# Reordering the gating stage of the output projection on the vector engine: all skip-and-scale products of a group first, then all gate products

A Trainium2 kernel in raw Bass, reviewed for correctness before it was run.

## The reference

~~~python
import numpy as np
import jax
import jax.numpy as jnp
def _softmax(x, axis=-1):
    return jax.nn.softmax(x, axis=axis)
def _gelu(x):
    return jax.nn.gelu(x, approximate=True)
def _silu(x):
    return jax.nn.silu(x)
def _sigmoid(x):
    return jax.nn.sigmoid(x)
def _layernorm(x, axis=-1, eps=1e-05):
    m = jnp.mean(x, axis=axis, keepdims=True)
    v = jnp.var(x, axis=axis, keepdims=True)
    return (x - m) / jnp.sqrt(v + eps)
def _scatter_add(tgt, idx, src, axis=0):
    return tgt.at[idx].add(src)
def _segment_sum(src, seg, n):
    return jax.ops.segment_sum(src, seg, n)
kernel_name = 'mk_cond_resid_d4_seqx_r4_2d7332'
def setup_inputs(seed: int=0):
    np.random.seed(seed)
    _w = jnp.asarray
    def _rec_inputs():
        import jax
        import jax.numpy as jnp
        _rk = jax.random.key(seed)
        x = 7.22e-05 + 1 * jax.random.normal(jax.random.fold_in(_rk, 1), (64, 64, 256), jnp.float32)
        _lenS = 64 - jax.random.randint(jax.random.fold_in(_rk, 7), (64,), 0, max(1, 64 // 4) + 1, jnp.int32)
        _lenS2 = 64 - jax.random.randint(jax.random.fold_in(_rk, 8), (64,), 0, max(1, 64 // 4) + 1, jnp.int32)
        cond_2048 = 0.997298 + 0.498944 * jax.random.normal(jax.random.fold_in(_rk, 11), (64, 512), jnp.float32)
        return (x, cond_2048)
    x, cond_2048 = _rec_inputs()
    def _L0_cond_setup():
        import jax, jax.numpy as jnp
        import numpy as np
        EPS_IN = 1e-05
        EPS_DM = 1e-08
        def _dcoef(weight, style):
            return jax.lax.rsqrt(jnp.einsum('oi,bi->bo', jnp.square(weight), jnp.square(style)) + EPS_DM)
        key = jax.random.key(seed)
        ks = jax.random.split(key, 7)
        B, S, H = (8, 256, 256)
        lim = 1.0 / np.sqrt(H)
        u = lambda k, shp: jax.random.uniform(k, shp, jnp.float32, -lim, lim)
        return {'x': jax.random.normal(ks[0], (B, S, H), jnp.float32), 'q_weight': u(ks[1], (H, H)), 'k_weight': u(ks[2], (H, H)), 'v_weight': u(ks[3], (H, H)), 'w_weight': u(ks[4], (H, H)), 'u_weight': u(ks[5], (H, H)), 'styles': jax.random.normal(ks[6], (B, 2 * H), jnp.float32) * 0.5 + 1.0, 'num_heads': 16}
    _L0_cond_all = _L0_cond_setup()
    _L0_cond_in = {k: v for k, v in _L0_cond_all.items() if k in ('q_weight', 'k_weight', 'v_weight', 'w_weight', 'u_weight')}
    del _L0_cond_all
    def _L1_cond_setup():
        import jax, jax.numpy as jnp
        import numpy as np
        EPS_IN = 1e-05
        EPS_DM = 1e-08
        def _dcoef(weight, style):
            return jax.lax.rsqrt(jnp.einsum('oi,bi->bo', jnp.square(weight), jnp.square(style)) + EPS_DM)
        key = jax.random.key(seed)
        ks = jax.random.split(key, 7)
        B, S, H = (8, 256, 256)
        lim = 1.0 / np.sqrt(H)
        u = lambda k, shp: jax.random.uniform(k, shp, jnp.float32, -lim, lim)
        return {'x': jax.random.normal(ks[0], (B, S, H), jnp.float32), 'q_weight': u(ks[1], (H, H)), 'k_weight': u(ks[2], (H, H)), 'v_weight': u(ks[3], (H, H)), 'w_weight': u(ks[4], (H, H)), 'u_weight': u(ks[5], (H, H)), 'styles': jax.random.normal(ks[6], (B, 2 * H), jnp.float32) * 0.5 + 1.0, 'num_heads': 16}
    _L1_cond_all = _L1_cond_setup()
    _L1_cond_in = {k: v for k, v in _L1_cond_all.items() if k in ('q_weight', 'k_weight', 'v_weight', 'w_weight', 'u_weight')}
    del _L1_cond_all
    def _L2_cond_setup():
        import jax, jax.numpy as jnp
        import numpy as np
        B, S, D_MODEL, D_INNER, D_STATE = (4, 1024, 256, 512, 16)
        key = jax.random.key(seed)
        ks = jax.random.split(key, 12)
        inp = {'x': jax.random.normal(ks[0], (B, S, D_MODEL), jnp.float32), 't_emb': jax.random.normal(ks[1], (B, D_INNER), jnp.float32), 'W_in': jax.random.normal(ks[2], (2 * D_INNER, D_MODEL), jnp.float32) * 0.02, 'W_conv': jax.random.normal(ks[3], (D_INNER, 1, 4), jnp.float32) * 0.1, 'b_conv': jnp.zeros((D_INNER,), jnp.float32), 'ln_g': jnp.ones((D_INNER,), jnp.float32), 'ln_b': jnp.zeros((D_INNER,), jnp.float32), 'W_xproj': jax.random.normal(ks[4], (3 * D_STATE, D_INNER), jnp.float32) * 0.02, 'W_dt': jax.random.normal(ks[5], (D_STATE, D_STATE), jnp.float32) * 0.01, 'b_dt': jax.random.uniform(ks[6], (D_STATE,), jnp.float32) * 0.1, 'A_log': jax.random.normal(ks[7], (D_STATE,), jnp.float32) * 0.1, 'D': jnp.ones((D_INNER,), jnp.float32) * 0.1, 'W_out': jax.random.normal(ks[8], (D_MODEL, D_INNER), jnp.float32) * 0.02}
        return inp
    _L2_cond_all = _L2_cond_setup()
    _L2_cond_in = {k: v for k, v in _L2_cond_all.items() if k in ('W_in', 'W_conv', 'b_conv', 'ln_g', 'ln_b', 'W_xproj', 'W_dt', 'b_dt', 'A_log', 'D', 'W_out')}
    del _L2_cond_all
    def _L3_cond_setup():
        import jax, jax.numpy as jnp
        import numpy as np
        B, S, D_MODEL, D_INNER, D_STATE = (4, 1024, 256, 512, 16)
        key = jax.random.key(seed)
        ks = jax.random.split(key, 12)
        inp = {'x': jax.random.normal(ks[0], (B, S, D_MODEL), jnp.float32), 't_emb': jax.random.normal(ks[1], (B, D_INNER), jnp.float32), 'W_in': jax.random.normal(ks[2], (2 * D_INNER, D_MODEL), jnp.float32) * 0.02, 'W_conv': jax.random.normal(ks[3], (D_INNER, 1, 4), jnp.float32) * 0.1, 'b_conv': jnp.zeros((D_INNER,), jnp.float32), 'ln_g': jnp.ones((D_INNER,), jnp.float32), 'ln_b': jnp.zeros((D_INNER,), jnp.float32), 'W_xproj': jax.random.normal(ks[4], (3 * D_STATE, D_INNER), jnp.float32) * 0.02, 'W_dt': jax.random.normal(ks[5], (D_STATE, D_STATE), jnp.float32) * 0.01, 'b_dt': jax.random.uniform(ks[6], (D_STATE,), jnp.float32) * 0.1, 'A_log': jax.random.normal(ks[7], (D_STATE,), jnp.float32) * 0.1, 'D': jnp.ones((D_INNER,), jnp.float32) * 0.1, 'W_out': jax.random.normal(ks[8], (D_MODEL, D_INNER), jnp.float32) * 0.02}
        return inp
    _L3_cond_all = _L3_cond_setup()
    _L3_cond_in = {k: v for k, v in _L3_cond_all.items() if k in ('W_in', 'W_conv', 'b_conv', 'ln_g', 'ln_b', 'W_xproj', 'W_dt', 'b_dt', 'A_log', 'D', 'W_out')}
    del _L3_cond_all
    return {'x': x, 'cond_2048': cond_2048, 'L0_cond_q_weight': _L0_cond_in['q_weight'], 'L0_cond_k_weight': _L0_cond_in['k_weight'], 'L0_cond_v_weight': _L0_cond_in['v_weight'], 'L0_cond_w_weight': _L0_cond_in['w_weight'], 'L0_cond_u_weight': _L0_cond_in['u_weight'], 'L1_cond_q_weight': _L1_cond_in['q_weight'], 'L1_cond_k_weight': _L1_cond_in['k_weight'], 'L1_cond_v_weight': _L1_cond_in['v_weight'], 'L1_cond_w_weight': _L1_cond_in['w_weight'], 'L1_cond_u_weight': _L1_cond_in['u_weight'], 'L2_cond_W_in': _L2_cond_in['W_in'], 'L2_cond_W_conv': _L2_cond_in['W_conv'], 'L2_cond_b_conv': _L2_cond_in['b_conv'], 'L2_cond_ln_g': _L2_cond_in['ln_g'], 'L2_cond_ln_b': _L2_cond_in['ln_b'], 'L2_cond_W_xproj': _L2_cond_in['W_xproj'], 'L2_cond_W_dt': _L2_cond_in['W_dt'], 'L2_cond_b_dt': _L2_cond_in['b_dt'], 'L2_cond_A_log': _L2_cond_in['A_log'], 'L2_cond_D': _L2_cond_in['D'], 'L2_cond_W_out': _L2_cond_in['W_out'], 'L3_cond_W_in': _L3_cond_in['W_in'], 'L3_cond_W_conv': _L3_cond_in['W_conv'], 'L3_cond_b_conv': _L3_cond_in['b_conv'], 'L3_cond_ln_g': _L3_cond_in['ln_g'], 'L3_cond_ln_b': _L3_cond_in['ln_b'], 'L3_cond_W_xproj': _L3_cond_in['W_xproj'], 'L3_cond_W_dt': _L3_cond_in['W_dt'], 'L3_cond_b_dt': _L3_cond_in['b_dt'], 'L3_cond_A_log': _L3_cond_in['A_log'], 'L3_cond_D': _L3_cond_in['D'], 'L3_cond_W_out': _L3_cond_in['W_out']}
def reference(x, cond_2048, L0_cond_q_weight, L0_cond_k_weight, L0_cond_v_weight, L0_cond_w_weight, L0_cond_u_weight, L1_cond_q_weight, L1_cond_k_weight, L1_cond_v_weight, L1_cond_w_weight, L1_cond_u_weight, L2_cond_W_in, L2_cond_W_conv, L2_cond_b_conv, L2_cond_ln_g, L2_cond_ln_b, L2_cond_W_xproj, L2_cond_W_dt, L2_cond_b_dt, L2_cond_A_log, L2_cond_D, L2_cond_W_out, L3_cond_W_in, L3_cond_W_conv, L3_cond_b_conv, L3_cond_ln_g, L3_cond_ln_b, L3_cond_W_xproj, L3_cond_W_dt, L3_cond_b_dt, L3_cond_A_log, L3_cond_D, L3_cond_W_out):
    import jax
    import jax.numpy as jnp
    def _L0_cond_ref(x, q_weight, k_weight, v_weight, w_weight, u_weight, styles, num_heads):
        import jax, jax.numpy as jnp
        import numpy as np
        EPS_IN = 1e-05
        EPS_DM = 1e-08
        def _dcoef(weight, style):
            return jax.lax.rsqrt(jnp.einsum('oi,bi->bo', jnp.square(weight), jnp.square(style)) + EPS_DM)
        B, S, H = x.shape
        nh = num_heads
        d = H // nh
        scale = jnp.asarray(d, x.dtype) ** (-0.5)
        s1 = styles[:, :H]
        s2 = styles[:, H:]
        x = x * s1[:, None, :]
        mu = jnp.mean(x, axis=-1, keepdims=True)
        var = jnp.mean(jnp.square(x - mu), axis=-1, keepdims=True)
        x = (x - mu) * jax.lax.rsqrt(var + EPS_IN)
        q_dc = _dcoef(q_weight, s1)
        k_dc = _dcoef(k_weight, s1)
        v_dc = _dcoef(v_weight, s1)
        w_dc = _dcoef(w_weight, s2)
        u_dc = _dcoef(u_weight, s2)
        def heads(t):
            return t.reshape(B, S, nh, d).transpose(0, 2, 1, 3)
        q = heads(jnp.einsum('bsh,oh->bso', x, q_weight) * q_dc[:, None, :])
        k = heads(jnp.einsum('bsh,oh->bso', x, k_weight) * k_dc[:, None, :])
        v_flat = jnp.einsum('bsh,oh->bso', x, v_weight) * v_dc[:, None, :] * s2[:, None, :]
        skip = v_flat
        v = heads(v_flat)
        attn = jnp.einsum('bhqd,bhkd->bhqk', q, k) * scale
        attn = jax.nn.softmax(attn, axis=-1)
        out = jnp.einsum('bhqk,bhkd->bhqd', attn, v).transpose(0, 2, 1, 3).reshape(B, S, H)
        out = jnp.einsum('bsh,oh->bso', out, w_weight) * w_dc[:, None, :]
        skip = jnp.einsum('bsh,oh->bso', skip, u_weight) * u_dc[:, None, :]
        return out + skip
    def _L1_cond_ref(x, q_weight, k_weight, v_weight, w_weight, u_weight, styles, num_heads):
        import jax, jax.numpy as jnp
        import numpy as np
        EPS_IN = 1e-05
        EPS_DM = 1e-08
        def _dcoef(weight, style):
            return jax.lax.rsqrt(jnp.einsum('oi,bi->bo', jnp.square(weight), jnp.square(style)) + EPS_DM)
        B, S, H = x.shape
        nh = num_heads
        d = H // nh
        scale = jnp.asarray(d, x.dtype) ** (-0.5)
        s1 = styles[:, :H]
        s2 = styles[:, H:]
        x = x * s1[:, None, :]
        mu = jnp.mean(x, axis=-1, keepdims=True)
        var = jnp.mean(jnp.square(x - mu), axis=-1, keepdims=True)
        x = (x - mu) * jax.lax.rsqrt(var + EPS_IN)
        q_dc = _dcoef(q_weight, s1)
        k_dc = _dcoef(k_weight, s1)
        v_dc = _dcoef(v_weight, s1)
        w_dc = _dcoef(w_weight, s2)
        u_dc = _dcoef(u_weight, s2)
        def heads(t):
            return t.reshape(B, S, nh, d).transpose(0, 2, 1, 3)
        q = heads(jnp.einsum('bsh,oh->bso', x, q_weight) * q_dc[:, None, :])
        k = heads(jnp.einsum('bsh,oh->bso', x, k_weight) * k_dc[:, None, :])
        v_flat = jnp.einsum('bsh,oh->bso', x, v_weight) * v_dc[:, None, :] * s2[:, None, :]
        skip = v_flat
        v = heads(v_flat)
        attn = jnp.einsum('bhqd,bhkd->bhqk', q, k) * scale
        attn = jax.nn.softmax(attn, axis=-1)
        out = jnp.einsum('bhqk,bhkd->bhqd', attn, v).transpose(0, 2, 1, 3).reshape(B, S, H)
        out = jnp.einsum('bsh,oh->bso', out, w_weight) * w_dc[:, None, :]
        skip = jnp.einsum('bsh,oh->bso', skip, u_weight) * u_dc[:, None, :]
        return out + skip
    def _L2_cond_ref(x, t_emb, W_in, W_conv, b_conv, ln_g, ln_b, W_xproj, W_dt, b_dt, A_log, D, W_out):
        import jax, jax.numpy as jnp
        import numpy as np
        B, S, D_MODEL, D_INNER, D_STATE = (4, 1024, 256, 512, 16)
        d_inner = W_conv.shape[0]
        d_state = A_log.shape[0]
        xr, gate = jnp.split(x @ W_in.T, 2, axis=-1)
        xr = xr + t_emb[:, None, :]
        xc = jax.lax.conv_general_dilated(xr.transpose(0, 2, 1), W_conv, (1,), [(3, 0)], feature_group_count=d_inner, dimension_numbers=('NCH', 'OIH', 'NCH')) + b_conv[None, :, None]
        xc = jax.nn.silu(xc).transpose(0, 2, 1)
        mu = xc.mean(-1, keepdims=True)
        var = xc.var(-1, keepdims=True)
        xn = (xc - mu) / jnp.sqrt(var + 1e-05) * ln_g + ln_b
        Bm, Cm, dt = jnp.split(xn @ W_xproj.T, 3, axis=-1)
        dt = jnp.tanh(dt @ W_dt.T + b_dt) * 0.01
        A = -jnp.tanh(A_log)
        Ad = 1.0 + dt * A
        Bd = Bm * jnp.minimum(jnp.linalg.norm(xn, axis=-1, keepdims=True), 1.0)
        h0 = jnp.zeros((xn.shape[0], d_state, d_inner), xn.dtype)
        def step(h, inputs):
            ad, bd, xt, ct = inputs
            h = jnp.clip(h * ad[:, :, None] + bd[:, :, None] * xt[:, None, :], -10.0, 10.0)
            yt = jnp.einsum('bd,bdh->bh', ct, h)
            return (h, yt)
        _, ys = jax.lax.scan(step, h0, (Ad.transpose(1, 0, 2), Bd.transpose(1, 0, 2), xn.transpose(1, 0, 2), Cm.transpose(1, 0, 2)))
        y = ys.transpose(1, 0, 2) + D * xn
        return y * jax.nn.silu(gate) @ W_out.T
    def _L3_cond_ref(x, t_emb, W_in, W_conv, b_conv, ln_g, ln_b, W_xproj, W_dt, b_dt, A_log, D, W_out):
        import jax, jax.numpy as jnp
        import numpy as np
        B, S, D_MODEL, D_INNER, D_STATE = (4, 1024, 256, 512, 16)
        d_inner = W_conv.shape[0]
        d_state = A_log.shape[0]
        xr, gate = jnp.split(x @ W_in.T, 2, axis=-1)
        xr = xr + t_emb[:, None, :]
        xc = jax.lax.conv_general_dilated(xr.transpose(0, 2, 1), W_conv, (1,), [(3, 0)], feature_group_count=d_inner, dimension_numbers=('NCH', 'OIH', 'NCH')) + b_conv[None, :, None]
        xc = jax.nn.silu(xc).transpose(0, 2, 1)
        mu = xc.mean(-1, keepdims=True)
        var = xc.var(-1, keepdims=True)
        xn = (xc - mu) / jnp.sqrt(var + 1e-05) * ln_g + ln_b
        Bm, Cm, dt = jnp.split(xn @ W_xproj.T, 3, axis=-1)
        dt = jnp.tanh(dt @ W_dt.T + b_dt) * 0.01
        A = -jnp.tanh(A_log)
        Ad = 1.0 + dt * A
        Bd = Bm * jnp.minimum(jnp.linalg.norm(xn, axis=-1, keepdims=True), 1.0)
        h0 = jnp.zeros((xn.shape[0], d_state, d_inner), xn.dtype)
        def step(h, inputs):
            ad, bd, xt, ct = inputs
            h = jnp.clip(h * ad[:, :, None] + bd[:, :, None] * xt[:, None, :], -10.0, 10.0)
            yt = jnp.einsum('bd,bdh->bh', ct, h)
            return (h, yt)
        _, ys = jax.lax.scan(step, h0, (Ad.transpose(1, 0, 2), Bd.transpose(1, 0, 2), xn.transpose(1, 0, 2), Cm.transpose(1, 0, 2)))
        y = ys.transpose(1, 0, 2) + D * xn
        return y * jax.nn.silu(gate) @ W_out.T
    x = x + _L0_cond_ref(x, L0_cond_q_weight, L0_cond_k_weight, L0_cond_v_weight, L0_cond_w_weight, L0_cond_u_weight, cond_2048, 16)
    x = x + _L1_cond_ref(x, L1_cond_q_weight, L1_cond_k_weight, L1_cond_v_weight, L1_cond_w_weight, L1_cond_u_weight, cond_2048, 16)
    x = x + _L2_cond_ref(x, cond_2048, L2_cond_W_in, L2_cond_W_conv, L2_cond_b_conv, L2_cond_ln_g, L2_cond_ln_b, L2_cond_W_xproj, L2_cond_W_dt, L2_cond_b_dt, L2_cond_A_log, L2_cond_D, L2_cond_W_out)
    x = x + _L3_cond_ref(x, cond_2048, L3_cond_W_in, L3_cond_W_conv, L3_cond_b_conv, L3_cond_ln_g, L3_cond_ln_b, L3_cond_W_xproj, L3_cond_W_dt, L3_cond_b_dt, L3_cond_A_log, L3_cond_D, L3_cond_W_out)
    return x
_drawn_inputs = setup_inputs
def setup_inputs(seed=0):
    import zlib
    import numpy as np
    out = dict(_drawn_inputs(seed))
    spreads = {'L2_cond_b_conv': (0.0, 0.1),
     'L2_cond_ln_g': (1.0, 0.2),
     'L2_cond_ln_b': (0.0, 0.1),
     'L2_cond_D': (0.10000000149011612, 0.6),
     'L3_cond_b_conv': (0.0, 0.1),
     'L3_cond_ln_g': (1.0, 0.2),
     'L3_cond_ln_b': (0.0, 0.1),
     'L3_cond_D': (0.10000000149011612, 0.6)}
    factors = {'L2_cond_W_dt': 64.0,
     'L2_cond_b_dt': 64.0,
     'L2_cond_A_log': 34.325,
     'L3_cond_W_dt': 64.0,
     'L3_cond_b_dt': 61.369,
     'L3_cond_A_log': 28.627}
    for name, (base, spread) in spreads.items():
        noise = np.random.default_rng([zlib.crc32(name.encode()), seed]).standard_normal(out[name].shape)
        drawn = base * np.exp(spread * noise) if base else spread * noise
        out[name] = jnp.asarray(drawn.astype(out[name].dtype))
    for name, factor in factors.items():
        out[name] = (out[name] * factor).astype(out[name].dtype)
    return out
~~~

## The kernel before

This version passed the check below.

Parts that the change does not touch are left out, as marked.

~~~python
import math
import numpy as np
import concourse.bass as bass
from concourse import mybir
from contextlib import ExitStack
B, S, H, DI, N = 64, 64, 256, 512, 16
HEADS = 16
HD = H // HEADS
P = 128
GB = P // N
G = B // GB
TOK = GB * S
HC, DC = H // P, DI // P
TT = TOK // P
LAYERS = 2
QW = 4
PASSES = G // QW
CH = 4
CHUNKS = S // CH
PARTS = 3
SPREAD = 4
XROWS = SPREAD * PARTS * GB
CROW = XROWS
KROWS = CROW + 1
LANE = 32
XB, XT = 4, 2
HALVES = S // XT
STRIP = (2 * CH - 1) * GB
MID = (CH - 1) * GB
NB = N + 1
CLIP = 10.0
EPS_IN, EPS_DM = 1e-5, 1e-8
TABLES = PARTS * PARTS + 2 * QW
SSM_LOADS = 6
LN_EXP_SET, SILU_TANH_SET = 6, 18
LEAST = 1e-18
GAP = 704
TAIL = 3
YB = 4
def cond_resid_kernel(nc, xT, condT, attw, win, wconv, chan, wxp, wdt, dtv, wout, dskip,
                      ident_d, spread_d, fold_d, masks_d, rowmask_d, ones_x, out):
    f32, bf16 = mybir.dt.float32, mybir.dt.bfloat16
    ALU, ACT, AX = mybir.AluOpType, mybir.ActivationFunctionType, mybir.AxisListType
    ds = bass.ds
    def scratch(name, shape, dt):
        return nc.dram_tensor(name, shape, dt, kind="Internal").ap()
# ... lines 47 to 54 left out
    with es:
        es.enter_context(nc.allow_non_contiguous_dma(reason="a few short columns for each group"))
        def sem(name):
            return es.enter_context(nc.semaphore(name))
        def sb(name, shape, dt=f32, where=None):
            return (where or es).enter_context(nc.sbuf_tensor(name, shape, dt))
        PS = es.enter_context(nc.psum_tensor("PS", [P, 8, 512], f32))
        X = sb("X", [P, G, HC, TOK])
# ... lines 63 to 170 left out
        R = sb("R", [P, QW, DI], where=scan)
# ... lines 172 to 237 left out
        AT = LAYERS * G
        USED, READY, KEPT, W0 = 16, 20, 2, 32
        Y_STORES = PASSES * (CHUNKS // 2) * 16
        TV_STORES = 2 * PARTS
        PICK = 4 * 16
        XQ = PARTS * 16
# ... lines 244 to 1416 left out
        def _(v):
# ... lines 1418 to 1667 left out
            for l in range(LAYERS):
# ... lines 1669 to 1681 left out
                                           op0=ALU.mult, op1=ALU.add).then_inc(rem_r, 1)
                def mean_rows(n):
                    v.wait_ge(mid_r, n * 2 + (2 * AT + 1))
                    v.scalar_tensor_tensor(out=rows3[:, :], in0=middle[:, :], scalar=below[1], in1=remain[:, :],
                                           op0=ALU.mult, op1=ALU.add).then_inc(row_r, 1)
                def std_rest(n):
                    v.wait_ge(hi_r, n * 2 + (2 * AT + 2))
                    v.scalar_tensor_tensor(out=remain[:, :], in0=high[:, :], scalar=below[0], in1=zr[:, :],
                                           op0=ALU.mult, op1=ALU.add).then_inc(rem_r, 1)
                def std_rows(n):
                    v.wait_ge(mid_r, n * 2 + (2 * AT + 2))
                    v.scalar_tensor_tensor(out=rows3[:, :], in0=middle[:, :], scalar=below[1], in1=remain[:, :],
                                           op0=ALU.mult, op1=ALU.add).then_inc(row_r, 1)
                def inverse_std(it, bank):
                    v.wait_ge(zv_mm, it + 1)
                    v.wait_ge(zg_r, it * 2 + 2)
                    root(zr[:, :], PS[:, bank, 0:P], EPS_IN, zr[:, :], zve[:, :], zr_r, it * 3)
                def gained(it, m, bank):
                    v.wait_ge(zb_mm, it + 1)
                    v.scalar_tensor_tensor(out=z[:, m, :], in0=z[:, m, :], scalar=Ch[:, m, 1:2], in1=PS[:, bank, :],
                                           op0=ALU.mult, op1=ALU.mult).then_inc(xg_r, 1)
                def norm_bound(it):
                    v.wait_ge(nrm_mm, it + 1)
                    v.tensor_scalar(n2[:, :], PS[:, 7, 0:P], 1.0, LEAST, ALU.min, ALU.max).then_inc(n2_r, 1)
                def decay(it):
                    v.wait_ge(dtt_r, it + 1)
                    v.wait_ge(pick_st, it * PICK + PICK)
                    alone(v)
                    v.tensor_scalar(am[:, :], dtt[:, :], A01[:, 0:1], 1.0, ALU.mult, ALU.add).then_inc(am_r, 1)
                def over_last(it):
                    v.wait_ge(am_r, it + 1)
                    v.reciprocal(rc[:, :], am[:, :]).then_inc(rc_r, 4)
                def inverse_norm(it):
                    v.wait_ge(n2_r, it + 1)
                    v.wait_ge(ng_r, it * 2 + 2)
                    root(mn[:, :], n2[:, :], 0.0, mn[:, :], n3[:, :], mn_r, it * 3)
                    v.tensor_tensor(mn[:, :], mn[:, :], n2[:, :], ALU.mult).then_inc(mm_r, 1)
                def over_decay(it):
                    v.wait_ge(mm_r, it + 1)
                    v.wait_ge(rc_r, it * 4 + 4)
                    v.tensor_tensor(mr[:, :], mn[:, :], rc[:, :], ALU.mult).then_inc(mr_r, 1)
                def scaled_b(it):
                    v.wait_ge(mr_r, it + 1)
                    v.wait_ge(C_r, it + 1)
                    v.tensor_tensor(rB[:, :], PS[:, 6, 0:P], mr[:, :], ALU.mult).then_inc(rB_r, 1)
                def carried(it):
                    v.wait_ge(rB_r, it + 1)
                    v.tensor_tensor(tiled(eC[:, :])[:, :, 0:S - 1], tiled(Cn[:, :])[:, :, 0:S - 1], tiled(rB[:, :])[:, :, 1:S],
                                    ALU.mult).then_inc(eC_r, 1)
                def rest(it, k, bank):
                    v.wait_ge(xh_r, it * TT + k + 1)
                    v.tensor_tensor(xr1[:, k, :], PS[:, bank, :], xh[:, k, :], ALU.subtract).then_inc(xr1_r, 1)
                def split_b(it):
                    v.wait_ge(tv_st, it * (TV_STORES * 16) + TV_STORES * 16)
                    v.wait_ge(tok_mm, it + 1)
                    alone(v)
                    v.tensor_copy(tvp[:, 0, :], PS[:, 7, 0:P]).then_inc(tv_s, 1)
                    v.wait_ge(tv_s, it * 4 + 1)
                    v.tensor_tensor(tvr[:, :], PS[:, 7, 0:P], tvp[:, 0, :], ALU.subtract).then_inc(tv_s, 1)
                    v.wait_ge(tv_s, it * 4 + 2)
                    v.tensor_copy(tvp[:, 1, :], tvr[:, :]).then_inc(tv_s, 1)
                    v.wait_ge(tv_s, it * 4 + 3)
                    v.tensor_tensor(tvp[:, 2, :], tvr[:, :], tvp[:, 1, :], ALU.subtract).then_inc(tv_s, 1)
                def body(it, g, ahead):
                    inverse_std(it, 4)
                    conv(it + 1, 0, 0)
                    std_rest(it)
                    embed(it + 1, g + 1, 3)
                    std_rows(it)
                    conv(it + 1, 1, 0)
                    gained(it, 0, 5)
                    gained(it, 1, 5)
                    gained(it, 2, 5)
                    gained(it, 3, 5)
                    conv(it + 1, 2, 0)
                    conv(it + 1, 0, 1)
                    conv(it + 1, 0, 2)
                    conv(it + 1, 1, 1)
                    conv(it + 1, 1, 2)
                    conv(it + 1, 2, 1)
                    conv(it + 1, 0, 3)
                    rest(it, 0, 0)
                    conv(it + 1, 2, 2)
                    conv(it + 1, 1, 3)
                    conv(it + 1, 2, 3)
                    decay(it)
                    if ahead:
                        embed(it + 2, g + 2, 0)
                    rest(it, 1, 1)
                    norm_bound(it)
                    rest(it, 2, 2)
                    inverse_norm(it)
                    mean_rest(it + 1)
                    over_decay(it)
                    scaled_b(it)
                    carried(it)
                    mean_rows(it + 1)
                    rest(it, 3, 3)
                    centred(it + 1, 0)
                    centred(it + 1, 1)
                    centred(it + 1, 2)
                    centred(it + 1, 3)
                    if ahead:
                        embed(it + 2, g + 2, 1)
                    if ahead:
                        embed(it + 2, g + 2, 2)
                    split_b(it)
                def last_group(n):
                    it = l * G + G - 1
                    if n == 1:
                        inverse_std(it, 6)
                    if n == 2:
                        std_rest(it)
                    if n == 3:
                        std_rows(it)
                    if n in (4, 5):
                        for m in (2 * n - 8, 2 * n - 7):
                            gained(it, m, 7)
                    if n == 11:
                        norm_bound(it)
                    if n == 14:
                        decay(it)
                        over_last(it)
                        inverse_norm(it)
                    if n == 15:
                        over_decay(it)
                        scaled_b(it)
                        carried(it)
                    if n == 17:
                        split_b(it)
                    if n == 18:
                        rest(it, 0, 6)
                    if n == 20:
                        rest(it, 1, 7)
                    if n == 21:
                        rest(it, 2, 6)
                    if n == 23:
                        rest(it, 3, 7)
                for j, m in ((2, 0), (2, 1), (0, 2), (0, 3), (1, 2), (1, 3), (2, 2), (2, 3)):
                    conv(l * G, j, m)
                mean_rest(l * G)
                mean_rows(l * G)
                for m in range(DC):
                    centred(l * G, m)
                embed(l * G + 1, 1, 0)
                embed(l * G + 1, 1, 1)
                embed(l * G + 1, 1, 2)
                with v.Fori(0, G - 2) as g:
                    body(l * G + g, g, True)
                body(l * G + G - 2, G - 2, False)
                v.wait_ge(sg_st, l * (16 * G) + 16 * G + 16)
                alone(v)
                def step(pi, c2, s8, first):
                    n = c2 * 8 + s8
                    for w in range(QW):
                        v.wait_ge(pe_w, pi * (QW * S) + n * QW + w + 1 + W0)
                        if first and s8 == 0:
                            if w == 0:
                                v.wait_ge(pe_yq, pi * (2 * S) - 4 + USED)
                            v.tensor_scalar(q[:, 0, w, :], PS[:, w, :], -1.0, CLIP, ALU.mult, ALU.add).then_inc(dv_q, 1)
                            continue
                        v.wait_ge(ac_r, pi * (QW * S) + n * QW - QW + w + 1 + READY)
                        if w % 2 == 0 and first and s8 < 3:
                            v.wait_ge(pe_yq, pi * (2 * S) - 2 + USED)
                        elif w % 2 == 0:
                            v.wait_ge(pe_yq, pi * (2 * S) + n * 2 - 6 + w // 2 + 1 + USED)
                        v.scalar_tensor_tensor(out=q[:, s8 % 2, w, :], in0=R[:, w, :], scalar=2 * CLIP, in1=PS[:, w, :],
                                               op0=ALU.min, op1=ALU.subtract).then_inc(dv_q, 1)
                def keep_y(pi, ck, h):
                    v.wait_ge(pe_yq, pi * (2 * S) + ck * (2 * CH) + 2 * CH + USED)
                    v.wait_ge(y_out[h], pi * (CHUNKS // 2 * 16) + (ck - h) * 8 + 16)
                    v.tensor_copy(ys[:, h, :], PS[:, 4 + h, :]).then_inc(dv_y, 1)
                def eight(pi, c2, first, before, between=None):
                    for s8 in range(8):
                        if between:
                            between(c2 * 8 + s8)
                        step(pi, c2, s8, first)
                        if s8 == 2 and before:
                            keep_y(pi, c2 * 2 - 1, 1)
                        if s8 == 6:
                            keep_y(pi, c2 * 2, 0)
                for ps in range(PASSES):
                    pi = l * PASSES + ps
                    plain = TAIL if ps == 0 else 1
                    for c2 in range(plain):
                        eight(pi, c2, c2 == 0, ps > 0 or c2 > 0, last_group if ps == 0 else None)
                    with v.Fori(plain, CHUNKS // 2) as c2:
                        eight(pi, c2, False, True)
                pi = l * PASSES + PASSES - 1
                for p in range(2):
                    v.wait_ge(ac_r, pi * (QW * S) + QW * S - QW + 2 * p + 2 + READY)
                    v.tensor_scalar(R[:, 2 * p:2 * p + 2, :], R[:, 2 * p:2 * p + 2, :], 2 * CLIP, -CLIP, ALU.min, ALU.add).then_inc(ep_q, 1)
                keep_y(l * PASSES + PASSES - 1, CHUNKS - 1, 1)
                def gated(g):
                    it, u = l * G + g, g % 2
                    v.wait_ge(po_in[u], (l * (G // 2) + g // 2) * 32 + 32)
                    for m in range(DC):
                        v.wait_ge(po_mm, it * DC + m + 1)
                        v.scalar_tensor_tensor(out=yf[:, m, :], in0=xnp[:, u, m, :], scalar=Dsk[:, m, :], in1=PS[:, m, :],
                                               op0=ALU.mult, op1=ALU.add).then_inc(yf_r, 1)
                        v.wait_ge(yf_r, it * DC + m + 1 + DC)
                        v.tensor_tensor(yg[:, u, m, :], yf[:, m, :], sgp[:, u, m, :], ALU.mult).then_inc(yg_r, 1)
                def residual(g):
                    v.wait_ge(o_mm, (l * G + g) * HC + HC)
                    xg = X[:, g, :, :].rearrange("p c t -> p (c t)")
                    u = g % 2
                    v.tensor_tensor(xg, PS[:, 4 + 2 * u:6 + 2 * u, :].rearrange("p c t -> p (c t)"), xg, ALU.add).then_inc(po_done, 1)
                v.wait_ge(so_in, l * 32 + 32)
                alone(v)
                gated(0)
                for g in range(G):
                    if g + 1 < G:
                        gated(g + 1)
                    elif l + 1 < LAYERS:
                        pads(l + 1)
                        for m in range(DC):
                            embed((l + 1) * G, 0, m)
                        for j in range(2):
                            for m in range(2):
                                conv((l + 1) * G, j, m)
                    residual(g)
def kernel(**inputs):
    import concourse.bacc as bacc
    from concourse.bass_utils import run_bass_kernel_spmd
    a = {k: np.asarray(v) for k, v in inputs.items()}
    def cols(w):
        return w.T.reshape(-1, P, w.shape[0]).transpose(1, 0, 2)
    def chan(v):
        return v.reshape(-1, P, v.shape[-1]).transpose(1, 0, 2)
    def lanes(v):
        return np.tile(np.pad(v, (0, LANE - N)), TT)
    def blocks(w):
        t = np.zeros((TT, LANE, TT, LANE), w.dtype)
        for j in range(TT):
            t[j, :N, j, :N] = w.T
        return t.reshape(P, P)
    def two(name, fn):
        return np.stack([fn(a[f"L{n}_cond_{name}"]) for n in (2, 3)])
    arrays = {
        "xT": a["x"].reshape(G, TOK, HC, P).transpose(3, 0, 2, 1),
        "condT": a["cond_2048"].reshape(B, DC, P).transpose(2, 1, 0),
        "attw": np.stack([np.stack([cols(a[f"L{n}_cond_{w}_weight"]) for w in "qkvwu"], axis=1) for n in (0, 1)]),
        "win": two("W_in", cols),
        "wconv": two("W_conv", lambda w: chan(w[:, 0, :])),
        "chan": np.stack([chan(np.stack([a[f"L{n}_cond_{v}"] for v in ("b_conv", "ln_g", "ln_b")], axis=1)) for n in (2, 3)]),
        "wxp": np.pad(two("W_xproj", cols).reshape(2, P, DC, 3, N), [(0, 0)] * 4 + [(0, 32 - N)]).reshape(2, P, DC, 96),
        "wdt": two("W_dt", blocks),
        "dtv": np.stack([np.stack([lanes(a[f"L{n}_cond_{v}"]) for v in ("b_dt", "A_log")], axis=1) for n in (2, 3)]),
        "wout": two("W_out", cols),
        "dskip": two("D", lambda d: chan(d[:, None])),
    }
    p = np.arange(P)
    arrays["ident"] = np.eye(P, dtype=np.float32)
    spread = ((p[:, None] // LANE == np.arange(TT)) & (p[:, None] % LANE < PARTS)).astype(np.float32)
    arrays["fold"] = (p == (p // LANE * LANE + N)[:, None]).astype(np.float32)
    arrays["masks"] = np.concatenate([(p[:, None] // HD % 2 == np.arange(2)), (p[:, None] // S == np.arange(2)),
                                      (p[:, None] // N == np.arange(GB)), -1.0 * (p[:, None] % LANE > np.arange(2))], axis=1).astype(np.float32)
    rowmask = ((p[:, None] // SPREAD % GB == np.arange(GB)) & (p[:, None] % SPREAD < PARTS) & (p[:, None] < XROWS)).astype(np.float32)
    nc = bacc.Bacc("TRN2", target_bir_lowering=False, num_devices=1)
    bf = mybir.dt.np(mybir.dt.bfloat16)
    arrays["rowmask"] = rowmask.astype(bf)
    arrays["spread"] = np.broadcast_to(spread[:, :, None], (P, TT, P)).astype(bf)
    arrays["ones"] = np.ones((XROWS // SPREAD + 1, XB // 2 * QW * XT * DI), bf)
    feed, args = {}, []
    for name in ("xT", "condT", "attw", "win", "wconv", "chan", "wxp", "wdt", "dtv", "wout", "dskip", "ident", "spread", "fold", "masks", "rowmask", "ones"):
        arr = np.ascontiguousarray(arrays[name])
        feed[f"in_{name}"] = arr
        args.append(nc.dram_tensor(f"in_{name}", arr.shape, mybir.dt.from_np(arr.dtype), kind="ExternalInput").ap())
    args.append(nc.dram_tensor("out_x", (P, G, HC, TOK), mybir.dt.float32, kind="ExternalOutput").ap())
    cond_resid_kernel(nc, *args)
    r = run_bass_kernel_spmd(nc, [feed], core_ids=[0])
    return np.ascontiguousarray(r.results[0]["out_x"].transpose(1, 3, 2, 0).reshape(B, S, H))
~~~

## The change

After the scan, `gated(g)` forms `yf = D*xn + y` for four channel blocks out of PSUM, then multiplies each block by the stored SiLU gate to give `yg` for the output projection. Previously each product waited at once for the sum issued just before it. The new order issues all four sums and then all four products, so by the time a product waits on `yf_r` its operand has had three further instructions in which to land. The PSUM banks are also released to the tensor engine earlier.

~~~diff
--- before.py
+++ after.py
@@ -1878,8 +1878,9 @@
                     for m in range(DC):
                         v.wait_ge(po_mm, it * DC + m + 1)
                         v.scalar_tensor_tensor(out=yf[:, m, :], in0=xnp[:, u, m, :], scalar=Dsk[:, m, :], in1=PS[:, m, :],
                                                op0=ALU.mult, op1=ALU.add).then_inc(yf_r, 1)
+                    for m in range(DC):
                         v.wait_ge(yf_r, it * DC + m + 1 + DC)
                         v.tensor_tensor(yg[:, u, m, :], yf[:, m, :], sgp[:, u, m, :], ALU.mult).then_inc(yg_r, 1)
                 def residual(g):
                     v.wait_ge(o_mm, (l * G + g) * HC + HC)
~~~

## The check

The check is the build for the chip, then a run in the instruction-level simulator with its race detector on. The run must end, and the outputs must be finite and agree with the reference within bounds. The ways it can end:

A. it passes
B. a data race: two accesses to the same memory (SBUF, PSUM or DRAM) that nothing orders, a PSUM bank conflict among them
C. a semaphore race: a wait that different increments can meet, or an increment or clear that is not ordered with a wait and can change what the wait sees
D. deadlock or hang: instructions wait on each other for ever, whether the build finds the cycle, the simulator stops, or the run times out
E. NaN or inf turns up in an output or on the way
F. wrong values: finite, but they differ from the reference by more than the check allows
G. a read of memory that was never written or still holds another tile's data, or an access out of bounds
H. the build refuses the kernel: no space, an operand or instruction that the hardware rules do not allow, or a check of the builder such as low-precision accumulation
I. the chip stops the program with an error

## The review, before the run

Only the vector engine's order inside `gated` changes. Operands, semaphores and increments per group stay the same: four `yf_r` and four `yg_r`.

**Read after write on `yf`.** Each product still has `v.wait_ge(yf_r, it * DC + m + 1 + DC)`. For `it=0` the four sums raise `yf_r` from 4 to 5, 6, 7, 8, and the products wait for 5, 6, 7, 8. For `it=15` the waits are 65 to 68. All these increments come from one in-order engine, so reaching `m+1` means that sum `m` is done. Later increments already in flight cannot stand in for an earlier one. The Trainium skill's VectorE page names a semaphore as a cure for a same-engine read after write, and it is kept.

**Slots of `yf`.** Four sums are now live at once. They go to `yf[:, m, :]` with `m` from 0 to 3, the same four slots as before, so nothing is overwritten inside a group.

**Reuse of `yf` by the next group.** This place deserves the least trust. The sum of block 0 in `gated(g+1)` overwrites what product 0 of `gated(g)` reads.
- In the old order, product 3's wait on sum 3 came after products 0 to 2. The wait for sum 2 of the next group likewise covered product 3. Every reuse therefore followed a completion wait.
- In the new order, the last `yf_r` wait of group g names sum 3, which is issued before all four products.
- The next `po_mm` wait probably proves only that the tensor engine saw the old sums done. The wait in `residual(g-1)` concerns an older group.
- What remains is program order on one engine: product 0, products 1 to 3, then the next sum 0, with `residual(g-1)` in between from the second group on.
- This is a write after a read in a strict FIFO engine. The earlier instruction takes in its operands before the later one writes. The measured hazards in the skill are reads after writes.
- A detector that demands a completion for any same-engine pair would report a data race here.

**PSUM banks 0 to 3.** Sum `m` reads `PS[:, m, :]` after `po_mm` reaches `it * DC + m + 1`. Its `yf_r` increment is attached to that read. If the tensor engine refills bank `m` on `yf_r`, it may start earlier, but only after the read of that bank. If it refills on `yg_r`, the product still follows its sum. The products touch no PSUM.

**Deadlock.** The new order needs all four `po_mm` before the first `yg_r`. It would hang only if the tensor engine consumed `yg` block 0 before producing `po` block 3 of the same group. That code is not shown. The schedule `gated(g+1)` before `residual(g)`, the two `yg` halves and the output banks `4 + 2 * u` point to pipelining by whole groups. Then `po` of group g always precedes its output matmul.

**`yg` halves.** `gated(g+1)` rewrites the half used by group g-1. `residual(g-1)` has already waited for `o_mm` of that group, which needs every matmul reading it. This is unchanged.

**`xnp` and `sgp` reloads.** The last `yg_r` of a group still implies that all four sums and products have finished. A reload gated on it stays safe. A reload of `xnp` gated on `yf_r` would also be safe, since the sum is its only reader here. `po_in[u]` is waited on once per group, as before.

**Layer end.** For the last group, `pads`, `embed` and `conv` follow the complete `gated(G-1)`, as before. `yf_r` and `yg_r` end at the same totals, so the next layer's offsets hold.

**Numerics, shapes, build.** The instructions are the same on the same data. There is no new space, operand form or dtype.

Chances: A 0.63, B 0.24, C 0.02, D 0.07, E 0.01, F 0.01, G 0.01, H 0.005, I 0.005.

Forecast: A

## The result

The version failed with a data race.

~~~text
RaceCondition: Single-core race (core 0)
WRITE(yf) without proper synchronization with prior op READ(yf) which is DVE instruction #1419, but this WRITE is only synchronized with DVE instructions through #1418.
Prior Instruction I-17227 : DVE TensorTensor wait:S[y_sum]>=5 out=[dt.float32@yg_set:[[4096, 128], [1, 512]]] in=[dt.float32@yf_set:[[2048, 128], [1, 512]], dt.float32@sgp_set:[[4096, 128], [1, 512]]] op=AluOpType.mult  update:S[y_gated]++1
Current Instruction I-17236 : DVE TensorScalarPtr wait:S[yturn_mm]>=5 out=[dt.float32@yf_set:[[2048, 128], [1, 512]]] in=[dt.float32@xnp_set+2048:[[4096, 128], [1, 512]], dt.float32@Dsk_set:[[4, 128], [1, 1]], dt.float32@PS_set:[[4096, 128], [1, 512]]] op0=AluOpType.mult reverse0=False op1=AluOpType.add reverse1=False apply_transpose=False is_tensor_scalar_addr=False is_scalar_tensor_tensor=True is_tensor_tensor_scan=False negate_second_output=False  update:S[y_sum]++1
~~~

## The repair

A later version passed the same check. Against the failing version:

~~~diff
--- before.py
+++ after.py
@@ -1869,18 +1869,20 @@
                         eight(pi, c2, False, True)
                 pi = l * PASSES + PASSES - 1
                 for p in range(2):
                     v.wait_ge(ac_r, pi * (QW * S) + QW * S - QW + 2 * p + 2 + READY)
                     v.tensor_scalar(R[:, 2 * p:2 * p + 2, :], R[:, 2 * p:2 * p + 2, :], 2 * CLIP, -CLIP, ALU.min, ALU.add).then_inc(ep_q, 1)
                 keep_y(l * PASSES + PASSES - 1, CHUNKS - 1, 1)
                 def gated(g):
                     it, u = l * G + g, g % 2
                     v.wait_ge(po_in[u], (l * (G // 2) + g // 2) * 32 + 32)
+                    if it:
+                        v.wait_ge(yg_r, it * DC)
                     for m in range(DC):
                         v.wait_ge(po_mm, it * DC + m + 1)
                         v.scalar_tensor_tensor(out=yf[:, m, :], in0=xnp[:, u, m, :], scalar=Dsk[:, m, :], in1=PS[:, m, :],
                                                op0=ALU.mult, op1=ALU.add).then_inc(yf_r, 1)
                     for m in range(DC):
                         v.wait_ge(yf_r, it * DC + m + 1 + DC)
                         v.tensor_tensor(yg[:, u, m, :], yf[:, m, :], sgp[:, u, m, :], ALU.mult).then_inc(yg_r, 1)
                 def residual(g):
                     v.wait_ge(o_mm, (l * G + g) * HC + HC)
~~~

## Why

**The fault.** The change splits one loop in `gated` into two. All four sums now write `yf[:, m, :]`, and only then do all four products read it. The next call of `gated` writes the same four slots again, and no wait between shows that the products have finished.

**The message.** By their values and updates, the tool's `y_sum`, `y_gated` and `yturn_mm` are the code's `yf_r`, `yg_r` and `po_mm`.

- The prior instruction waits for `y_sum` at 5. The code waits for `it * DC + m + 1 + DC`, which is 5 only for `it = 0`, `m = 0`. It is product 0 of group 0 and it reads slot 0 of `yf`.
- The current instruction waits for `yturn_mm` at 5. The code waits for `it * DC + m + 1`, which is 5 only for `it = 1`, `m = 0`. Its input `xnp_set+2048` agrees with `u = 1`, `m = 0`. It is sum 0 of group 1 and it writes slot 0 of `yf`.

**The order of events.**
- `gated(0)` issues sums 0 to 3, then products 0 to 3. The last `yf_r` wait is for 8, reached when sum 3 is done. Sum 3 comes directly before product 0. This fits the tool's bound: product 0 is #1419 and synchronisation reaches #1418.
- `gated(1)` follows at once. The first trip of the last loop calls it before `residual(0)`.
- It waits on `po_in[u]` and on `po_mm`. The report shows that neither carries the engine past #1418.

Sum 0 of group 1 therefore writes what product 0 of group 0 reads, ordered only by place in the queue.

**Why the old order passed.** Product 0 stood before sum 1, and the wait for sum 1 came after it. That wait proved product 0 done. The waits for sums 2 and 3 covered products 1 and 2. Product 3 was covered by the wait for sum 0 of the next group, well before its sum 3 wrote slot 3. The split removed all of these.

By the same reading, slots 1 to 3 and the later groups of a layer have the same gap. The `residual(g)` that stands between two such groups waits on `o_mm` for a group older than the last products issued. The tool reported only the first case; the others are not run.

**The repair.** `v.wait_ge(yg_r, it * DC)` stands before the four sums. Each group raises `yg_r` four times, each increment attached to a product. At `it = 1` it waits for 4, so all four products of group 0 have completed before any slot is rewritten. At `it = 15` it waits for 60, the products of all fifteen earlier groups. `if it:` leaves out only the first group, which has no products before it.

The wait adds a real order on completion; it does not hide the access from the detector. The split itself stays: with the reuse guarded, issuing the sums first passed the check. The printed difference holds no other lines.

**Not settled.** The evidence does not say whether the bound #1418 came from the vector engine's own `yf_r` wait or also from the tensor engine through `po_mm`, since that engine's code is left out. It also does not say what values the failing version would have given.

## On a chip

Nothing shown proves harm on a chip. The Trainium skill's PSUM page calls the VectorE queue strict FIFO, and its VectorE page measures stale data only for a read after a write with nothing between; here a write follows a read, with three other vector instructions between by the code's order. Harm therefore looks unlikely, but no skill page declares this case safe without a wait.

## The review in hindsight

The review found the place and the mechanism. It wrote that "the last `yf_r` wait of group g names sum 3, which is issued before all four products", and that a strict detector "would report a data race here". It gave B 0.24 and still chose A.

The finding "What remains is program order on one engine" was right. The step that went wrong is taking that order as enough for the check, because "The earlier instruction takes in its operands before the later one writes" and "The measured hazards in the skill are reads after writes". That argues about the chip. The check was a simulator run with its race detector on, and the forecast leaned, without support, on the detector taking queue order as enough for a write after a read.

The review held the decisive fact itself: in the old order "Every reuse therefore followed a completion wait." On `yf` the passing version thus gave no evidence that the detector tolerates an unguarded reuse, and the change removed exactly that cover. The code also puts a `yf_r` wait between a sum and a product on one engine, which shows that queue order was not relied on there. With `po_mm` judged to prove only the old sums, nothing closed the suspicion.

Its counts were right: waits of 5 to 8 for the first group and 65 to 68 for the last.

## What to carry to other kernels

When a loop of "produce, wait, consume" is split into two loops, list what each old wait proved besides its own operand: where producer and consumer share one in-order engine, a wait on a later producer may also have proved that earlier consumers were done. For each buffer that the next trip rewrites, find the wait that proves the last reader complete, such as one on that reader's own semaphore, even when reader and writer share an engine. This detector did not accept queue order on one engine for a write after a read; a wait on the readers' semaphore before the first rewrite did pass.
